# A change to a kernel

A Trainium2 kernel in raw Bass. Each change is traced through the code before it is run; then its result is given, and at the end why.

## The inputs

From the reference program:

~~~python
kernel_name = 'mk_metaformer_d1_conv_nhwc256_r4_3808c6'
~~~

The reference program's inputs, by name, type and shape:

~~~text
x: float32 [4, 32, 32, 64]
L0_conv_ln_g: float32 [64]
L0_conv_ln_b: float32 [64]
L0_conv_in_proj_w: float32 [256, 64]
L0_conv_conv_w: float32 [128, 4]
L0_conv_conv_b: float32 [128]
L0_conv_x_proj_w: float32 [36, 128]
L0_conv_dt_proj_w: float32 [128, 4]
L0_conv_dt_proj_b: float32 [128]
L0_conv_A_log: float32 [128, 16]
L0_conv_D: float32 [128]
L0_conv_out_proj_w: float32 [64, 128]
L0_conv_proj_w: float32 [64, 64]
L0_conv_proj_b: float32 [64]
L0_conv_skip_scale: float32 [1]
L0_ffn_gate_w: float32 [64, 8]
L0_ffn_gate_b: float32 [8]
L0_ffn_w1: float32 [8, 64, 256]
L0_ffn_b1: float32 [8, 256]
L0_ffn_w2: float32 [8, 256, 64]
L0_ffn_b2: float32 [8, 64]
~~~

## The kernel

This version passes the check below. Parts that the changes do not touch are left out, as marked.

~~~python
from contextlib import ExitStack
import concourse.bass as bass
from concourse import mybir
ALU = mybir.AluOpType
ACT = mybir.ActivationFunctionType
AX = mybir.AxisListType.X
F32 = mybir.dt.float32
BF16 = mybir.dt.bfloat16
I32 = mybir.dt.int32
P = 128
B, H, W, C = 4, 32, 32, 64
L = H * W
T = L // P
DI = 2 * C
N = 16
R = 4
TAPS = 4
HALF = 512
E, F = 8, 256
CAP = (B * L * 5 // 4 + E - 1) // E
ET = CAP // P
LN_C_EPS, LN_EPS = 1e-6, 1e-5
HX = C + E
CHUNKS = [(e, k0, k1) for e in range(E) for k0, k1 in ((0, 3), (3, ET))]
BLOCKS = 2 * E
BAR = 2.0 ** 100
R_RES, R_PRB, R_ID, ROW = C, 2 * C, 2 * C + 1, 2 * C + 2
LT = 2
LW = LT * P
UNITS = [(b, 0, T) for b in range(B - 1)] + [(B - 1, 0, T - LT), (B - 1, T - LT, LT)]
V = len(UNITS)
LAST, CARRY = V - 1, V - 2
NOWHERE = 1 << 20
CSLOTS = 4
class Chain:
    def __init__(self, eng, sem, turn, steps):
        self.eng, self.sem, self.base, self.steps, self.n = eng, sem, turn * steps, steps, 0
    def __call__(self, ins):
        self.n += 1
        assert self.n <= self.steps
        ins.then_inc(self.sem, 1)
        self.eng.wait_ge(self.sem, self.base + self.n)
    def end(self):
        assert self.n == self.steps, (self.n, self.steps)
def metaformer_layer(nc, x, ln_g, ln_b, in_proj_w, conv_w, conv_b, x_proj_w, dt_proj_w, dt_proj_b, A_log,
# ... lines 46 to 49 left out
    slots_dram = nc.dram_tensor("slots", (E * CAP, ROW), F32, kind="Internal").ap()
    bc_rows = nc.dram_tensor("bc_rows", (B, 2 * N, L), F32, kind="Internal").ap()
    with ExitStack() as ctx:
        def sb(name, shape, dt=F32):
            return ctx.enter_context(nc.sbuf_tensor(name, shape, dt))
        def sem(name):
            return ctx.enter_context(nc.semaphore(name))
        Bp = ctx.enter_context(nc.psum_tensor("Bp", [P, L], F32))
        Cp = ctx.enter_context(nc.psum_tensor("Cp", [P, L], F32))
        Yp = ctx.enter_context(nc.psum_tensor("Yp", [P, L], F32))
        M0 = ctx.enter_context(nc.psum_tensor("M0", [P, HALF], F32))
        M1 = ctx.enter_context(nc.psum_tensor("M1", [P, HALF], F32))
# ... lines 62 to 93 left out
        ggw = sb("ggw", [C, E])
# ... lines 95 to 108 left out
        PW = sb("PW", [C + 1, C])
# ... lines 110 to 129 left out
        bs = sb("bs", [P, 25, T])
        y2 = sb("y2", [P, T, C])
        sq = sb("sq", [P, T, C])
# ... lines 133 to 135 left out
        bT = sb("bT", [C + 1, L])
# ... lines 137 to 140 left out
        earlier = sb("earlier", [P, E, T], BF16)
# ... lines 142 to 145 left out
        def within(buf, start, *dims):
            size = 1
            for d in dims:
                size *= d
            flat = buf[:, :, :].rearrange("p a l -> p (a l)")[:, start:start + size]
            names = "abcd"[:len(dims)]
            if len(dims) == 1:
                return flat
            return flat.rearrange(f"p ({' '.join(names)}) -> p {' '.join(names)}",
                                  **{k: d for k, d in zip(names[1:], dims[1:])})
# ... lines 156 to 171 left out
        def four(buf):
            return buf.rearrange("p (n l) -> p n l", n=4)
# ... lines 174 to 187 left out
            sem, "dt_tr dt_ev dt_mm dt_ready g_half g_rel g_raw".split())
        n_sum, n_xm, n_sq, n_var, n_rstd, n_root, n_z = map(sem, "n_sum n_xm n_sq n_var n_rstd n_root n_z".split())
        (f_tr, f_top, f_mx, f_xcr, f_mz, f_zr, f_silu, f_gate, f_bc, f_row, f_dt, f_am, f_abs, f_exp, f_one, f_ln, f_sq, f_less, f_high, f_pick, f_delta, f_dus, f_du) = map(sem, (
             "f_tr f_top f_mx f_xcr f_mz f_zr f_silu f_gate f_bc f_row "
             "f_dt f_am f_abs f_exp f_one f_ln f_sq f_less f_high f_pick f_delta f_dus f_du").split())
        s_mul, s_dA, s_scan, s_pP, s_sum, s_hl = map(sem, "s_mul s_dA s_scan s_pP s_sum s_hl".split())
        (b_yg, b_op, b_sq, b_y2, b_var, b_rs, b_n2, b_tr, b_n2T, b_pr, b_t1, b_tr3, b_h3T, b_lg, b_cg, b_var3, b_rs3,
         b_lgt, b_h3, b_ld, b_ex, b_oh, b_base, b_acc, b_pos, b_prb, b_ids, b_idx, b_dve, b_dve2, b_dve3, b_res,
         b_sent) = map(sem, (
             "b_yg b_op b_sq b_y2 b_var b_rs b_n2 b_tr b_n2T b_pr b_t1 b_tr3 b_h3T b_lg b_cg b_var3 b_rs3 "
             "b_lgt b_h3 b_ld b_ex b_oh b_base b_acc b_pos b_prb b_ids b_idx b_dve b_dve2 b_dve3 b_res b_sent").split())
        fill_done, w1_zero, bars = sem("fill_done"), sem("w1_zero"), sem("bars")
        b_hx, d_tr, d_xT, d_up, d_hid, d_dn, d_dve, d_diff, d_fin, d_out = map(
            sem, "b_hx d_tr d_xT d_up d_hid d_dn d_dve d_diff d_fin d_out".split())
        e_in = [sem(f"e_in{e}") for e in range(E)]
        e_out = [sem(f"e_out{i}") for i in range(2)]
        e_zero, e_tr, e_xT, e_up, e_h0, e_h1, e_dn, e_y, e_yo, e_dve, e_diff = map(sem, (
            "e_zero e_tr e_xT e_up e_h0 e_h1 e_dn e_y e_yo e_dve e_diff").split())
        def at(buf, b):
            return buf[:, b % 2, :]
        def at_half(buf, b, q):
            return buf[:, b % 2, q * HALF:(q + 1) * HALF]
        def at_tiles(buf, b):
            return buf[:, bass.ds(b, 1), :, :].rearrange("p b t c -> p (b t) c")
        def over(col, n):
            return col.unsqueeze(2).broadcast_to([P, col.shape[1], n])
        def last(v):
            return v == LAST
        def mixer_bank(v):
            return Cp[:, 0:HALF] if last(v) else M0[:, :]
        def turn_bank(v, q):
            if last(v):
                return Yp[:, 0:HALF]
            return (M1, M0 if v == CARRY else M1)[q][:, :]
        def ring(q):
            return (N * LAST - 3 + q) % 3
        def span(v):
            return slice(UNITS[v][1] * P, (UNITS[v][1] + UNITS[v][2]) * P)
        HB = [slice(0, HALF), slice(HALF, L)]
        def whole(v):
            return UNITS[v][2] > T // 2
        def pieces(v):
            c = span(v)
            return [slice(max(c.start, h.start), min(c.stop, h.stop)) for h in HB if max(c.start, h.start) < min(c.stop, h.stop)]
        def quad(v, q):
            return max(0, min(4, UNITS[v][2] - 4 * q))
        def quads(v):
            return sum((UNITS[i][2] + 3) // 4 for i in range(v))
        def sent(v):
            return 16 + 16 * sum(UNITS[i][2] for i in range(v))
        def rows(v):
            return rows_[:, v % 2]
        def work(i, nt):
            return M0[:, i * T * E:i * T * E + nt * E].rearrange("p (t e) -> p t e", e=E)
        def column(i, nt):
            return M0[:, 6 * T * E + i * T:6 * T * E + i * T + nt]
        def tiles(psum, n, k=T):
            return psum.rearrange("p (t c) -> p t c", t=k)[:, :, 0:n]
        def bank(f, stage, q):
            if stage == "norm":
                return (M0, M1)[q][:, :]
            return (M1 if (stage, q) == ("conv", 0) else M0)[:, :]
        block = ctx.enter_context(nc.Block())
        @block.sync
        def _(sp):
            sp.dma_start(xs_in[:, 0], x_dram[0]).then_inc(x_first, 16)
            for dst, src in ((wi[:, :, :], in_proj_w.rearrange("(h p) c -> p h c", p=P)), (cw[:, :], conv_w)):
                sp.dma_start(dst, src).then_inc(w_first, 16)
            for dst, src in ((gcol[:, :], ln_g.unsqueeze(1)), (bcol[:, :], ln_b.unsqueeze(1)),
                             (cb[:, :], conv_b.unsqueeze(1))):
                sp.dma_start(dst, src).then_inc(w_cols, 16)
            for dst, src in ((dtw[:, :], dt_proj_w), (xdt[:, :], x_proj_w[0:R, :]),
                             (xbc[:, :], x_proj_w[R:R + 2 * N, :]), (dtb[:, :], dt_proj_b.unsqueeze(1))):
                sp.dma_start(dst, src).then_inc(w_dt, 16)
            sp.dma_start(xs_in[:, 1:B], x_dram[1:B].rearrange("b p t c -> p b t c")).then_inc(x_rest, 16)
            for dst, src in ((alog[:, :], A_log), (Dcol[:, :], D.unsqueeze(1)),
# ... lines 264 to 266 left out
                             (b1r[:, :], b1.rearrange("e (h f) -> (e h) f", h=2))):
                sp.dma_start(dst, src).then_inc(w_in, 16)
            def late():
                for dst, src in ((w1s[0:C, :, :], w1.rearrange("e c f -> c e f")),
                                 (w2s[:, :, :, :], w2.rearrange("e (h f) c -> f e h c", h=2)),
                                 (b2s[:, :, :], b2.unsqueeze(0).broadcast_to([P, E, C])), (b2z[C:HX, :], b2)):
                    sp.dma_start(dst, src).then_inc(late_in, 16)
            def store_rows(s):
                sp.wait_ge(f_row, 2 * s + 2)
                sp.dma_start(bc_rows[s], bcs[0:2 * N, s % 2, :]).then_inc(bc_stored, 16)
            def bring_B(v, n):
                k, b, c = N * v + n, UNITS[v][0], span(v)
                if k >= CSLOTS:
                    sp.wait_ge(s_mul, k - CSLOTS + 1)
                sp.dma_start(bsb[:, k % CSLOTS, c], bc_rows[b, n:n + 1, c].broadcast_to([P, c.stop - c.start])
                             ).then_inc(b_in[k % CSLOTS], 16)
            def bring_C(v, n):
                k, b, c = N * v + n, UNITS[v][0], span(v)
                if k >= CSLOTS:
                    sp.wait_ge(s_pP, k - CSLOTS + 1)
                sp.dma_start(csb[:, k % CSLOTS, c], bc_rows[b, N + n:N + n + 1, c].broadcast_to([P, c.stop - c.start])
                             ).then_inc(c_in[k % CSLOTS], 16)
            def store_residual(v):
                b, t0, nt = UNITS[v]
                sp.wait_ge(b_t1, v + 1)
                sp.dma_start(out_dram[b, :, t0:t0 + nt, :], rows(v)[:, 0:nt, R_RES:R_RES + C]).then_inc(b_res, 16)
            def bring_four(q, which):
                b, c = UNITS[LAST][0], span(LAST)
                dst, sems, r = ((rows_B[q], qb_in, 4 * q), (rows_C[q], qc_in, N + 4 * q))[which]
                sp.dma_start(dst, bc_rows[b, r:r + 4, c].unsqueeze(0).broadcast_to([P, 4, LW])).then_inc(sems[q], 16)
# ... lines 297 to 380 left out
            def scan(v, n):
                k, c = N * v + n, span(v)
                pool.wait_ge(c_in[k % CSLOTS], 16 * (k // CSLOTS + 1))
                pool.wait_ge(s_scan, k + 1)
                if k >= 4:
                    pool.wait_ge(s_sum, k - 3)
                po.tensor_tensor(prod[:, k % 4, c], h[:, k % 3, c], csb[:, k % CSLOTS, c], ALU.mult).then_inc(s_pP, 1)
            def front(f, n):
                if n == 10:
                    pool.wait_ge(f_ln, f + 1)
                    po.tensor_tensor(tabs[:, :], yt_free[:, :], tabs[:, :], ALU.subtract).then_inc(f_less, 1)
                if n == 11:
                    po.tensor_tensor(trel[:, :], trel[:, :], ex[:, :], ALU.add).then_inc(f_high, 1)
                if n == 13:
                    pool.wait_ge(f_pick, f + 1)
                    pool.wait_ge(f_high, f + 1)
                    if f >= 2:
                        pool.wait_ge(s_dA, N * (f - 1))
                    po.tensor_tensor(at(delta, f), trel[:, :], tabs[:, :], ALU.subtract).then_inc(f_delta, 1)
                if n == 14:
                    pool.wait_ge(f_delta, f + 1)
                    po.tensor_tensor(te[:, :], at(delta, f), at(u, f), ALU.mult).then_inc(f_dus, 1)
            def back(v, n):
                b, t0, nt = UNITS[v]
                if n == 13:
                    if v:
                        m = UNITS[v - 1][2]
                        pool.wait_ge(b_pos, v)
                        po.tensor_tensor(earlier[:, :, 0:m], earlier[:, :, 0:m], oh[:, :, 0:m], ALU.add).then_inc(b_acc, 1)
                    if not last(v):
                        if v >= 2:
                            pool.wait_ge(b_sent, sent(v - 1))
                        po.tensor_copy(rows(v)[:, 0:nt, R_ID:R_ID + 1].bitcast(I32),
                                       ids[:, b, t0:t0 + nt].unsqueeze(2)).then_inc(b_ids, 1)
            def scatter(v, t0, t1):
                if t0 == 0:
                    pool.wait_ge(b_sent, sent(v))
                pool.wait_ge(b_idx, v + 1)
                pool.wait_ge(b_h3, v + 1)
                pool.wait_ge(b_prb, v + 1)
                pool.wait_ge(b_ids, v + 1)
                for t in range(t0, t1):
                    po.indirect_dma_start(slots_dram[:, :], bass.IndirectOffsetOnAxis(ap=slot[:, v % 2, t:t + 1], axis=0),
                                          rows(v)[:, t, :], None, bounds_check=last_slot,
                                          oob_is_err=False).then_inc(b_sent, 16)
# ... lines 426 to 439 left out
            def products(p):
                k, w = N * LAST + 2 * p, slice(p % 2 * 2 * LW, (p % 2 + 1) * 2 * LW)
                buf = h[:, ring(p // 2), w]
                pool.wait_ge(qc_in[p // 2], 16)
                pool.wait_ge(s_scan, k + 2)
                po.tensor_tensor(buf, buf, rows_C[p // 2].rearrange("p n l -> p (n l)")[:, w], ALU.mult).then_inc(s_pP, 2)
# ... lines 446 to 466 left out
        def _(act):
            ac = nc.scalar
            def act_set():
                ac.preload_act_table_set("natural_log_exp_and_others")
            def front(f, n):
# ... lines 472 to 517 left out
                if n in (11, 12):
                    q = n - 11
                    act.wait_ge(f_mz, 2 * f + q + 1)
                    if f >= 2:
                        act.wait_ge(b_yg, f - 1)
                    ac.activation(at_half(sz, f, q), M0[:, :], ACT.Copy).then_inc(f_zr, 1)
                if n == 12 and f == B - 1:
                    act.drain()
# ... lines 526 to 531 left out
            def decay(v, n):
                k, c = N * v + n, span(v)
                if k >= 3:
                    act.wait_ge(s_scan, k - 2)
                ac.activation(dA[:, k % 3, c], at(delta, UNITS[v][0])[:, c], ACT.Exp, scale=aneg[:, n:n + 1]).then_inc(s_dA, 1)
            def decay_last(n):
                q = n // 4
                if q < 3:
                    act.wait_ge(s_scan, N * LAST - 2 + q)
                else:
                    act.wait_ge(s_scan, N * LAST + 4)
                ac.activation(dA[:, ring(q), n % 4 * LW:(n % 4 + 1) * LW], at(delta, B - 1)[:, span(LAST)], ACT.Exp,
                              scale=aneg[:, n:n + 1]).then_inc(s_dA, 1)
            def carry(n):
                k = N * CARRY + n
                act.wait_ge(s_scan, k + 1)
                ac.activation(hl[:, n:n + 1], h[:, k % 3, span(CARRY).stop - 1:span(CARRY).stop], ACT.Copy).then_inc(s_hl, 1)
            def inverse_root(o, nt):
                ac.activation(bs[:, o + 1, 0:nt], bs[:, o, 0:nt], ACT.Ln, scale=1.0 / C, bias=eps5[:, 0:1])
                act.drain()
                return ac.activation(bs[:, o + 2, 0:nt], bs[:, o + 1, 0:nt], ACT.Exp, scale=-0.5)
            def back(v, n):
                nt = UNITS[v][2]
                if n == 2:
                    act.wait_ge(b_op, v + 1)
                    ac.activation(sq[:, 0:nt, :], tiles(mixer_bank(v)[:, 0:nt * C], C, nt), ACT.Square).then_inc(b_sq, 1)
                    if v < CARRY:
                        ac.activation(y2[:, 0:nt, :], tiles(M0[:, 0:nt * C], C, nt), ACT.Copy).then_inc(b_y2, 1)
                if n == 3:
                    act.wait_ge(b_var, v + 1)
                    inverse_root(0, nt).then_inc(b_rs, 1)
                    if v < CARRY:
                        act.drain()
                        for t in range(nt):
                            ins = ac.activation(n2[:, t, 0:C], y2[:, t, :], ACT.Copy, scale=bs[:, 2, t:t + 1])
                        ins.then_inc(b_n2, 1)
                if n in (5, 6) and quad(v, n - 5):
                    q, w = n - 5, quad(v, n - 5) * P
                    act.wait_ge(b_tr, quads(v) + q + 1)
                    ac.activation(bT[:, q * HALF:q * HALF + w], turn_bank(v, q)[0:C + 1, 0:w], ACT.Copy).then_inc(b_n2T, 1)
                if n in (8, 9) and quad(v, n - 8):
                    q, w = n - 8, quad(v, n - 8) * P
                    act.wait_ge(b_tr3, quads(v) + q + 1)
                    ac.activation(bT[0:C, q * HALF:q * HALF + w], turn_bank(v, q)[0:C, 0:w], ACT.Copy).then_inc(b_h3T, 1)
                if n in (10, 11) and quad(v, n - 10):
                    q, m = n - 10, quad(v, n - 10)
                    act.wait_ge(b_lg, quads(v) + q + 1)
                    src = tiles(turn_bank(v, q)[:, 0:m * C], C, m)
                    ac.activation(sq[:, 4 * q:4 * q + m, :], src, ACT.Square)
                    ac.activation(cg[:, 4 * q:4 * q + m, :], src, ACT.Copy).then_inc(b_cg, 1)
                if n == 13:
                    act.wait_ge(b_var3, v + 1)
                    inverse_root(10, nt).then_inc(b_rs3, 1)
                if n == 14:
                    act.wait_ge(b_ld, v + 1)
                    ac.activation(lex[:, 0:nt, :], ld[:, 0:nt, :], ACT.Exp).then_inc(b_ex, 1)
                if n == 15 and not last(v):
                    act.wait_ge(b_oh, v + 1)
                    ac.activation(bs[:, 23, 0:nt], bs[:, 21, 0:nt], ACT.Copy, scale=-float(CAP),
                                  bias=float(E * CAP)).then_inc(b_base, 1)
                if n == (15 if v == CARRY else 13) and not last(v):
                    act.drain()
                    if v >= 2:
                        act.wait_ge(b_sent, sent(v - 1))
                    for t in range(nt):
                        ins = ac.activation(rows(v)[:, t, 0:C], cg[:, t, :], ACT.Copy, scale=bs[:, 12, t:t + 1])
                    ins.then_inc(b_h3, 1)
            act_set()
            act.wait_ge(n_xm, 1)
            ac.activation(squares[:, 0:T, :], fz[:, 0], ACT.Square).then_inc(n_sq, 1)
            act.wait_ge(n_var, 1)
            act.wait_ge(pool_init, 3)
# ... lines 604 to 631 left out
            ins.then_inc(f_ln, 1)
            ac.activation(te[:, :], ex[:, :], ACT.Square, scale=0.5 ** 0.5).then_inc(f_sq, 1)
            for q in range(2):
                act.wait_ge(f_mz, q + 1)
# ... lines 636 to 639 left out
            ac.activation(pwT[:, :], M0[0:C, 0:C], ACT.Copy)
            ac.activation(b1c[:, :], M0[:, C:C + 2 * E], ACT.Copy).then_inc(w_ev, 1)
            act.drain()
            ac.activation(aneg[:, :], aneg[:, :], ACT.Copy, scale=-1.0)
            act.drain()
            def other_roots():
                act.wait_ge(w_mm, 1)
                ac.activation(woT[:, :], M0[:, 128:192], ACT.Copy)
                ac.activation(ggw[:, :], M0[0:C, 192:192 + E], ACT.Copy)
                ac.activation(PW[:, :], M0[0:C + 1, 256:256 + C], ACT.Copy).then_inc(w_ready, 1)
                act.wait_ge(n_var, 2)
                ac.activation(fs[:, 3, T:B * T], fs[:, 2, T:B * T], ACT.Ln, scale=(1.0 + LN_EPS) / C, bias=in_eps[:, :])
                act.drain()
                ac.activation(fs[:, 5, T:B * T], fs[:, 3, T:B * T], ACT.Exp, scale=-0.5).then_inc(n_root, 1)
            for v in range(LAST):
# ... lines 655 to 658 left out
                    other_roots()
                for n in range(16):
                    if n + 2 < 16:
                        decay(v, n + 2)
                    if v == CARRY and n:
                        carry(n - 1)
                    if v and n < 8:
                        back(v - 1, n)
                    if v + 1 < B:
                        front(v + 1, n)
                    if v and n >= 8:
                        back(v - 1, n)
            for n in range(8):
                decay_last(n)
            carry(N - 1)
            for n in range(8, 12):
                decay_last(n)
            back(CARRY, 2)
            back(CARRY, 3)
            for n in range(12, N):
                decay_last(n)
            for n in (5, 6, 8, 9, 10, 11, 13, 14, 15):
                back(CARRY, n)
            def channels(i):
                e, k0, k1 = CHUNKS[i]
                act.wait_ge(e_tr, i + 1)
                if e >= 2:
                    act.wait_ge(e_up, 2 * (i - 3))
                ac.activation(xT[0:C, e % 2, k0 * P:k1 * P], Bp[0:C, 0:(k1 - k0) * P], ACT.Copy).then_inc(e_xT, 1)
            def hidden(i):
                e, k0, k1 = CHUNKS[i]
                c, w = slice(k0 * P, k1 * P), (k1 - k0) * P
                act.wait_ge(e_up, 2 * i + 1)
                if e >= 2:
                    act.wait_ge(e_dn, e - 1)
                ac.activation(h0[:, e % 2, c], Cp[:, 0:w], ACT.Relu, bias=b1c[:, 2 * e:2 * e + 1]).then_inc(e_h0, 1)
                act.wait_ge(e_up, 2 * i + 2)
                ac.activation(h1[:, e % 2, c], Cp[:, HALF:HALF + w], ACT.Relu,
                              bias=b1c[:, 2 * e + 1:2 * e + 2]).then_inc(e_h1, 1)
            def dense_hidden(j):
                act.wait_ge(d_up, j + 1)
                if j >= 2:
                    act.wait_ge(d_dn, j - 1)
                ac.activation(hid[:, j % 2, :], Yp[:, j % 2 * HALF:j % 2 * HALF + LW], ACT.Relu,
                              bias=b1c[:, j:j + 1]).then_inc(d_hid, 1)
            for n in (2, 3, 5, 8, 10, 13, 14):
                back(LAST, n)
            channels(0)
            for i in range(len(CHUNKS)):
                if i + 1 < len(CHUNKS):
                    channels(i + 1)
                hidden(i)
# ... lines 711 to 718 left out
        def _(pe):
            te_ = nc.tensor
            idn = ident[:, :]
            def idle(m):
                for _ in range(m):
                    te_.matmul(Bp[:, 0:HALF], idn, ident[:, :].unsqueeze(1).broadcast_to([P, 4, P]), start=True, stop=True)
            def front(f, n):
                if n == 0:
                    pe.wait_ge(n_z, 2)
                    pe.wait_ge(f_row, 2 * f)
                    if f >= 2:
                        pe.wait_ge(f_zr, 2 * f - 2)
                    if f >= 3:
                        pe.wait_ge(b_idx, f - 2)
                    for q in range(2):
                        for t in range(4):
                            ins = te_.transpose(bank(f, "norm", q)[0:C, t * P:(t + 1) * P], fz[:, f, 4 * q + t, :],
                                                idn)
                        ins.then_inc(f_tr, 1)
                if n in (2, 3):
                    q = n - 2
                    pe.wait_ge(f_top, 2 * f + q + 1)
                    if q == 1 and f >= 2:
                        pe.wait_ge(b_y2, f - 1)
                    dst = bank(f, "conv", q)
                    te_.matmul(dst, tapA[:, :], xnT[:, f % 3, q * HALF:(q + 1) * HALF], start=True, stop=False)
                    te_.matmul(dst, tapB[:, :], xnT[:, f % 3, 2 + q * HALF:2 + (q + 1) * HALF], start=False,
                               stop=True).then_inc(f_mx, 1)
                if n in (5, 6):
                    q = n - 5
                    if q == 0:
                        pe.wait_ge(f_silu, f + 1)
                    else:
                        pe.wait_ge(f_row, 2 * f + 1)
                    te_.matmul(bank(f, "rows", q), bcT[:, :, :].rearrange("p k r -> p (k r)"), at_half(u, f, q),
                               start=True, stop=True).then_inc(f_bc, 1)
                if n in (6, 7):
                    q = n - 6
                    if q == 0:
                        pe.wait_ge(f_row, 2 * f + 2)
                    else:
                        pe.wait_ge(f_am, 2 * f - 1)
                    te_.matmul(bank(f, "step", q), wdt[:, :], at_half(u, f, q), start=True, stop=True).then_inc(f_dt, 1)
                if n in (10, 11):
                    q = n - 10
                    if q == 0:
                        pe.wait_ge(f_am, 2 * f)
                    else:
                        pe.wait_ge(f_zr, 2 * f - 1)
                    te_.matmul(bank(f, "gate", q), wzT[:, :], xnT[0:C, f % 3, 3 + q * HALF:3 + (q + 1) * HALF], start=True,
                               stop=True).then_inc(f_mz, 1)
            def add_state(v, n):
                k, b = N * v + n, UNITS[v][0]
                if n == 0:
                    pe.wait_ge(b_yg, v)
                    pe.wait_ge(f_silu, b + 1)
                    for c in pieces(v):
                        te_.matmul(Yp[:, c], diagD[:, :], u[:, b % 2, c], start=True, stop=False,
                                   skip_group_check=True)
                pe.wait_ge(s_pP, k + 1)
                for c in pieces(v):
                    ins = te_.matmul(Yp[:, c], idn, prod[:, k % 4, c], start=False, stop=(n == 15),
                                     skip_group_check=True)
                ins.then_inc(s_sum, 1)
            def back(v, n):
                b, t0, nt = UNITS[v]
                if n == 1:
# ... lines 786 to 789 left out
                    for t in range(nt):
                        tok = 3 + (t0 + t) * P
                        te_.matmul(mixer_bank(v)[:, t * C:(t + 1) * C], xnT[0:C, b % 3, tok:tok + P], sk[:, :], start=(t == 0),
                                   stop=False, skip_group_check=True)
                    pe.wait_ge(b_yg, v + 1)
                    for t in range(nt):
                        tok = (t0 + t) * P
                        ins = te_.matmul(mixer_bank(v)[:, t * C:(t + 1) * C], yt[:, tok:tok + P], woT[:, :], start=False,
                                         stop=(t == nt - 1), skip_group_check=True)
                    ins.then_inc(b_op, 1)
                if n in (4, 5) and quad(v, n - 4):
                    q = n - 4
                    if q == 0:
                        pe.wait_ge(b_n2, v + 1)
                    elif v < CARRY:
                        pe.wait_ge(b_n2T, quads(v) + 1)
                    for t in range(quad(v, q)):
                        ins = te_.transpose(turn_bank(v, q)[0:C + 1, t * P:(t + 1) * P], n2[:, 4 * q + t, :], idn)
                    ins.then_inc(b_tr, 1)
                if n == 6:
                    if v < CARRY:
                        pe.wait_ge(b_n2T, quads(v + 1))
                    for t in range(nt):
                        if v >= CARRY and t % 4 == 0:
                            pe.wait_ge(b_n2T, quads(v) + t // 4 + 1)
                        ins = te_.matmul(turn_bank(v, 0)[:, t * C:(t + 1) * C], bT[:, t * P:(t + 1) * P], PW[:, :], start=True, stop=True)
                    ins.then_inc(b_pr, 1)
                if n in (8, 9) and quad(v, n - 8):
                    q = n - 8
                    if q == 0:
                        pe.wait_ge(b_t1, v + 1)
                    elif v < CARRY:
                        pe.wait_ge(b_h3T, quads(v) + 1)
                    for t in range(quad(v, q)):
                        ins = te_.transpose(turn_bank(v, q)[0:C, t * P:(t + 1) * P], rows(v)[:, 4 * q + t, R_RES:R_RES + C], idn)
                    ins.then_inc(b_tr3, 1)
                if n in (10, 11) and quad(v, n - 10):
                    q = n - 10
                    pe.wait_ge(b_h3T, quads(v + 1) if v < CARRY else quads(v) + q + 1)
                    if q == 1 and v < CARRY:
                        pe.wait_ge(b_cg, quads(v) + 1)
                    for t in range(quad(v, q)):
                        ins = te_.matmul(turn_bank(v, q)[:, t * C:(t + 1) * C], bT[0:C, (4 * q + t) * P:(4 * q + t + 1) * P],
                                         cen[:, :], start=True, stop=True)
                    ins.then_inc(b_lg, 1)
                if n == 12:
                    if v + 2 < B:
                        pe.wait_ge(f_zr, 2 * (v + 2))
                    if v == CARRY:
                        pe.wait_ge(b_cg, quads(v + 1))
                    if last(v):
                        pe.wait_ge(b_idx, v)
                    for t in range(nt):
                        ins = te_.matmul(M0[:, t * E:(t + 1) * E], bT[0:C, t * P:(t + 1) * P], ggw[:, :], start=True,
                                         stop=True)
                    ins.then_inc(b_lgt, 1)
                if n == 15:
                    pe.wait_ge(b_oh, v + 1)
                    rank = M1[:, T * E:2 * T * E].rearrange("p (e t) -> p e t", e=E)
                    te_.matmul(rank[:, :, 0:nt], tri[:, :], oh[:, :, 0:nt], start=True, stop=False, skip_group_check=True)
# ... lines 850 to 896 left out
            te_.transpose(M0[0:C, 0:C], pw[:, :], ident[0:C, 0:C])
            te_.transpose(M0[:, C:C + 2 * E], b1r[:, :], ident[0:2 * E, 0:2 * E]).then_inc(w_tr, 1)
            pe.wait_ge(w_fold, 1)
            pe.wait_ge(w_ev, 1)
            te_.matmul(M0[:, 128:192], wo[:, :], cen[:, :], start=True, stop=True)
            te_.matmul(M0[0:C, 192:192 + E], cen[:, :], gw[:, :], start=True, stop=True)
            te_.matmul(M0[0:C + 1, 256:256 + C], gfold[:, :], pwT[:, :], start=True, stop=False)
            te_.matmul(M0[0:C + 1, 256:256 + C], last1[:, :], pb[:, :], start=False, stop=True).then_inc(w_mm, 1)
            pe.wait_ge(w_ready, 1)
            for v in range(LAST):
                for n in range(16):
                    if v + 1 < B:
                        front(v + 1, n)
                        if n == 1:
                            pe.wait_ge(f_top, 2 * v + 4)
                        if n == 4:
                            pe.wait_ge(f_xcr, 2 * v + 1)
                    if n == 0 and v:
                        add_state(v - 1, 15)
                    if v:
                        back(v - 1, n)
                    if n:
                        add_state(v, n - 1)
            def turn(i):
                e, k0, k1 = CHUNKS[i]
                pe.wait_ge(e_in[e], 16)
                if i:
                    pe.wait_ge(e_xT, i)
                else:
                    pe.wait_ge(s_scan, N * V)
                for k in range(k0, k1):
                    ins = te_.transpose(Bp[0:C, (k - k0) * P:(k - k0 + 1) * P], xe[e][:, k, 0:C], idn)
                ins.then_inc(e_tr, 1)
            def up(i):
                e, k0, k1 = CHUNKS[i]
                pe.wait_ge(e_xT, i + 1)
                for k in range(2):
                    if i:
                        pe.wait_ge((e_h0, e_h1)[k], i)
                    else:
                        pe.wait_ge(s_mul, N * V)
                    te_.matmul(Cp[:, k * HALF:k * HALF + (k1 - k0) * P], w1s[:, e, k * P:(k + 1) * P],
                               xT[:, e % 2, k0 * P:k1 * P], start=True, stop=True).then_inc(e_up, 1)
            def down(e):
                pe.wait_ge(e_h0, 2 * e + 2)
                pe.wait_ge(e_h1, 2 * e + 2)
                if e:
                    pe.wait_ge(e_y, e)
                for k in range(ET):
                    for i, part in enumerate((h0, h1)):
                        ins = te_.matmul(Bp[:, HALF + k * C:HALF + (k + 1) * C], part[:, e % 2, k * P:(k + 1) * P],
                                         w2s[:, e, i, :], start=(i == 0), stop=(i == 1))
                ins.then_inc(e_dn, 1)
            def dense_turn():
                pe.wait_ge(b_hx, 1)
                pe.wait_ge(b_yg, V)
                for t in range(LT):
                    ins = te_.transpose(Yp[0:HX, HALF + t * P:HALF + (t + 1) * P], hx[:, t, :], idn)
                ins.then_inc(d_tr, 1)
            def dense_up(j):
                e, part = j // 2, j % 2
                if j < 2:
                    pe.wait_ge(d_xT, 1)
                else:
                    pe.wait_ge(d_hid, j - 1)
                te_.matmul(Yp[:, j % 2 * HALF:j % 2 * HALF + LW], w1s[0:HX, e, part * P:(part + 1) * P], hxT[0:HX, :], start=True,
                           stop=True).then_inc(d_up, 1)
            def dense_down(j):
                e, part = j // 2, j % 2
                if j == 0:
                    pe.wait_ge(b_idx, V)
                    for t in range(LT):
                        te_.matmul(M0[:, t * C:(t + 1) * C], hxT[0:HX, t * P:(t + 1) * P], b2z[0:HX, :], start=(t == 0),
                                   stop=False, skip_group_check=True)
                pe.wait_ge(d_hid, j + 1)
                for t in range(LT):
                    ins = te_.matmul(M0[:, t * C:(t + 1) * C], hid[:, j % 2, t * P:(t + 1) * P], w2s[:, e, part, :],
                                     start=False, stop=(j == BLOCKS - 1 and t == LT - 1), skip_group_check=True)
                ins.then_inc(d_dn, 1)
            def add_pair(p):
                k, c = N * LAST + 2 * p, span(LAST)
                if p == 0:
                    pe.wait_ge(b_yg, LAST)
                    te_.matmul(Yp[:, c], diagD[:, :], u[:, UNITS[LAST][0] % 2, c], start=True, stop=False,
                               skip_group_check=True)
                pe.wait_ge(s_pP, k + 2)
                for i in range(2):
                    ins = te_.matmul(Yp[:, c], idn, h[:, ring(p // 2), (p % 2 * 2 + i) * LW:(p % 2 * 2 + i + 1) * LW],
                                     start=False, stop=(p == 7 and i == 1), skip_group_check=True)
                ins.then_inc(s_sum, 2)
# ... lines 987 to 1031 left out
        def _(dve):
            ve = nc.vector
            X = mybir.AxisListType.X
            def front(f, n):
                if n == 12:
                    dve.wait_ge(f_less, f + 1)
                    dve.wait_ge(f_sq, f + 1)
                    ve.copy_predicated(tabs[:, :], small[:, :], te[:, :]).then_inc(f_pick, 1)
            def drive(v, n):
                k = N * v + n
                if k:
                    dve.wait_ge(s_scan, k)
                dve.wait_ge(b_in[k % CSLOTS], 16 * (k // CSLOTS + 1))
                ve.tensor_tensor(Bp[:, span(v)], Cp[:, span(v)], bsb[:, k % CSLOTS, span(v)], ALU.mult).then_inc(s_mul, 1)
            def drive_four(q):
                k, c = N * LAST + 4 * q, span(LAST)
                dve.wait_ge(s_scan, k)
                dve.wait_ge(qb_in[q], 16)
                ve.tensor_tensor(four(Bp[:, :]), Cp[:, c].unsqueeze(1).broadcast_to([P, 4, LW]), rows_B[q],
                                 ALU.mult).then_inc(s_mul, 4)
            def scan_last(n):
                k, q, w = N * LAST + n, n // 4, slice(n % 4 * LW, (n % 4 + 1) * LW)
                if n % 4 == 0:
                    if q < 3:
                        dve.wait_ge(s_pP, N * LAST - 2 + q)
                    else:
                        dve.wait_ge(s_sum, N * LAST + 4)
                    dve.wait_ge(s_mul, k + 4)
                dve.wait_ge(s_hl, max(n + 1, N - 2 + min(q, 2)))
                dve.wait_ge(s_dA, k + 1)
                ve.tensor_tensor_scan(h[:, ring(q), w], dA[:, ring(q), w], Bp[:, w], hl[:, n:n + 1], ALU.mult,
                                      ALU.add).then_inc(s_scan, 1)
            def scan(v, n):
                k, c = N * v + n, span(v)
                if k >= 3:
                    dve.wait_ge(s_pP, k - 2)
                if N * CARRY <= k - 3 < N * (CARRY + 1):
                    dve.wait_ge(s_hl, k - 3 - N * CARRY + 1)
                dve.wait_ge(s_mul, k + 1)
                dve.wait_ge(s_dA, k + 1)
                ve.tensor_tensor_scan(h[:, k % 3, c], dA[:, k % 3, c], Bp[:, c], 0.0, ALU.mult, ALU.add).then_inc(s_scan, 1)
                if n + 1 < 16:
                    drive(v, n + 1)
            def back(v, n):
                b, t0, nt = UNITS[v]
                c = span(v)
                if n == 0:
                    dve.wait_ge(s_sum, 16 * v + 16)
                    dve.wait_ge(f_gate, b + 1)
                    ve.tensor_tensor(yt[:, c], Yp[:, c], sz[:, b % 2, c], ALU.mult).then_inc(b_yg, 1)
                if n == 2:
                    dve.wait_ge(b_sq, v + 1)
                    ve.reduce_sum(bs[:, 0, 0:nt], sq[:, 0:nt, :], X).then_inc(b_var, 1)
                if n == 3 and v >= CARRY:
                    dve.wait_ge(b_rs, v + 1)
                    ve.tensor_tensor(n2[:, 0:nt, 0:C], tiles(mixer_bank(v)[:, 0:nt * C], C, nt), over(bs[:, 2, 0:nt], C),
                                     ALU.mult).then_inc(b_n2, 1)
                if n == 7:
                    dve.wait_ge(b_pr, v + 1)
                    if v >= 2:
                        dve.wait_ge(b_sent, sent(v - 1))
                        dve.wait_ge(b_res, 16 * (v - 1))
                    ve.tensor_tensor(rows(v)[:, 0:nt, R_RES:R_RES + C], tiles(turn_bank(v, 0)[:, 0:nt * C], C, nt),
                                     xs_in[:, b, t0:t0 + nt, :], ALU.add).then_inc(b_t1, 1)
                if n == 12:
                    dve.wait_ge(b_cg, quads(v + 1))
                    ve.reduce_sum(bs[:, 10, 0:nt], sq[:, 0:nt, :], X).then_inc(b_var3, 1)
                if n == 13:
                    link = Chain(dve, b_dve, v, 3)
                    dve.wait_ge(b_lgt, v + 1)
                    dve.wait_ge(b_rs3, v + 1)
                    link(ve.tensor_tensor(work(1, nt), work(0, nt), over(bs[:, 12, 0:nt], E), ALU.mult))
                    link(ve.tensor_tensor(work(2, nt), work(1, nt), gb[:, :].unsqueeze(1).broadcast_to([P, nt, E]), ALU.add))
                    link(ve.tensor_reduce(bs[:, 20, 0:nt], work(2, nt), X, ALU.max))
                    link.end()
                    ve.tensor_tensor(work(3, nt), work(2, nt), over(bs[:, 20, 0:nt], E), ALU.is_equal)
                    ve.tensor_tensor(ld[:, 0:nt, :], work(2, nt), over(bs[:, 20, 0:nt], E), ALU.subtract).then_inc(b_ld, 1)
                if n == 14:
                    link = Chain(dve, b_dve2, v, 2)
# ... lines 1111 to 1116 left out
                    ve.tensor_tensor(oh[:, :, 0:nt].rearrange("p e t -> p t e"), work(4, nt),
                                     over(bs[:, 21, 0:nt], E), ALU.is_equal).then_inc(b_oh, 1)
                    if last(v):
                        ve.tensor_tensor(hx[:, :, C:HX], work(4, nt), over(bs[:, 21, 0:nt], E), ALU.is_equal)
                        ve.tensor_tensor(hx[:, :, 0:C], cg[:, 0:nt, :], over(bs[:, 12, 0:nt], C),
                                         ALU.mult).then_inc(b_hx, 1)
                if n == 15:
                    link = Chain(dve, b_dve3, v, 5)
# ... lines 1125 to 1128 left out
                    else:
                        ve.reciprocal(rows(v)[:, 0:nt, R_PRB:R_PRB + 1], bs[:, 22, 0:nt].unsqueeze(2)).then_inc(b_prb, 1)
                    dve.wait_ge(b_pos, v + 1)
                    link(ve.tensor_tensor(work(5, nt), M1[:, T * E:2 * T * E].rearrange("p (e t) -> p t e", e=E)[:, 0:nt],
                                          oh[:, :, 0:nt].rearrange("p e t -> p t e"), ALU.mult))
                    link(ve.reduce_sum(column(0, nt), work(5, nt), X))
                    if last(v):
                        link(ve.tensor_scalar(bs[:, 24, 0:nt], column(0, nt), float(CAP), None, ALU.is_lt))
                        ve.tensor_tensor(bs[:, 23, 0:nt], bs[:, 24, 0:nt], bs[:, 19, 0:nt], ALU.mult).then_inc(b_idx, 1)
                        return
                    link(ve.tensor_scalar(bs[:, 24, 0:nt], column(0, nt), float(CAP), float(2 * E * CAP), ALU.is_ge, ALU.mult))
                    dve.wait_ge(b_base, v + 1)
                    link(ve.tensor_tensor(column(1, nt), column(0, nt), bs[:, 23, 0:nt], ALU.add))
                    link.end()
                    ve.tensor_tensor(slot[:, v % 2, 0:nt], column(1, nt), bs[:, 24, 0:nt], ALU.add).then_inc(b_idx, 1)
            ve.memset(w1s[C:P, :, :], 0.0).then_inc(w1_zero, 1)
            ve.memset(b2z[0:C, :], 0.0)
            x0, z0 = xs_in[:, 0], fz[:, 0]
            xr, zr = (buf[:, 1:B].rearrange("p b t c -> p (b t) c") for buf in (xs_in, fz))
            dve.wait_ge(x_first, 16)
            ve.reduce_sum(fs[:, 0, 0:T], x0, X).then_inc(n_sum, 1)
            dve.wait_ge(n_sum, 1)
            ve.scalar_tensor_tensor(z0, over(fs[:, 0, 0:T], C), -1.0 / C, x0, ALU.mult, ALU.add).then_inc(n_xm, 1)
            dve.wait_ge(n_sq, 1)
            ve.reduce_sum(fs[:, 2, 0:T], squares[:, 0:T, :], X).then_inc(n_var, 1)
            dve.wait_ge(n_rstd, 1)
            ve.tensor_tensor(z0, z0, over(fs[:, 5, 0:T], C), ALU.mult).then_inc(n_z, 1)
            dve.wait_ge(w_cols, 16 * 3)
            for q in range(2):
# ... lines 1158 to 1269 left out
_INS = ['x', 'L0_conv_ln_g', 'L0_conv_ln_b', 'L0_conv_in_proj_w', 'L0_conv_conv_w', 'L0_conv_conv_b',
# ... lines 1271 to 1273 left out
_OUTS = [((4, 32, 32, 64), 'float32')]
def kernel(**inputs):
# ... lines 1276 to 1281 left out
    for name in _INS:
        a = _np.ascontiguousarray(inputs[name])
        arrays[f"in_{name}_dram"] = a
        args.append(nc.dram_tensor(f"in_{name}_dram", a.shape, _mybir.dt.from_np(a.dtype), kind="ExternalInput").ap())
    for i, (shape, dtype) in enumerate(_OUTS):
        dt = _mybir.dt.from_np(_np.dtype(dtype))
        args.append(nc.dram_tensor(f"out_{i}_dram", shape, dt, kind="ExternalOutput").ap())
# ... lines 1289 to 1293 left out
~~~

## The check

Each version is built for the chip and then run in the instruction-level simulator with its race detector on. The run must end, and the outputs must be finite and agree with the reference within bounds. A version can fail by a data race, a semaphore race, a deadlock, NaN or inf, wrong values, a read of memory that it has not written, or a refusal by the build. The simulator fills memory that was never written with NaN and refuses most reads of bytes that still belong to an earlier tile.

## Change 1, to the kernel above

~~~diff
--- before.py
+++ after.py
@@ -191,10 +191,10 @@
              "f_tr f_top f_mx f_xcr f_mz f_zr f_silu f_gate f_bc f_row "
              "f_dt f_am f_abs f_exp f_one f_ln f_sq f_less f_high f_pick f_delta f_dus f_du").split())
         s_mul, s_dA, s_scan, s_pP, s_sum, s_hl = map(sem, "s_mul s_dA s_scan s_pP s_sum s_hl".split())
-        (b_yg, b_op, b_sq, b_y2, b_var, b_rs, b_n2, b_tr, b_n2T, b_pr, b_t1, b_tr3, b_h3T, b_lg, b_cg, b_var3, b_rs3,
+        (b_yg, b_op, b_sq, b_y2, b_rs, b_n2, b_tr, b_n2T, b_pr, b_t1, b_tr3, b_h3T, b_lg, b_cg, b_rs3,
          b_lgt, b_h3, b_ld, b_ex, b_oh, b_base, b_acc, b_pos, b_prb, b_ids, b_idx, b_dve, b_dve2, b_dve3, b_res,
          b_sent) = map(sem, (
-             "b_yg b_op b_sq b_y2 b_var b_rs b_n2 b_tr b_n2T b_pr b_t1 b_tr3 b_h3T b_lg b_cg b_var3 b_rs3 "
+             "b_yg b_op b_sq b_y2 b_rs b_n2 b_tr b_n2T b_pr b_t1 b_tr3 b_h3T b_lg b_cg b_rs3 "
              "b_lgt b_h3 b_ld b_ex b_oh b_base b_acc b_pos b_prb b_ids b_idx b_dve b_dve2 b_dve3 b_res b_sent").split())
         fill_done, w1_zero, bars = sem("fill_done"), sem("w1_zero"), sem("bars")
         b_hx, d_tr, d_xT, d_up, d_hid, d_dn, d_dve, d_diff, d_fin, d_out = map(
@@ -219,8 +219,18 @@
             if last(v):
                 return Yp[:, 0:HALF]
             return (M1, M0 if v == CARRY else M1)[q][:, :]
+        def products_bank(v, q, m):
+            if v < CARRY:
+                return M1[:, 4 * q * C:(4 * q + m) * C]
+            return turn_bank(v, q)[:, 0:m * C]
         def ring(q):
             return (N * LAST - 3 + q) % 3
+        def parts(v, n, first):
+            if v < CARRY:
+                return (0, 1) if n == first else ()
+            return (n - first,) if n in (first, first + 1) and quad(v, n - first) else ()
+        def logits(v, nt):
+            return (M1 if v < CARRY else M0)[:, 0:nt * E]
         def span(v):
             return slice(UNITS[v][1] * P, (UNITS[v][1] + UNITS[v][2]) * P)
         HB = [slice(0, HALF), slice(HALF, L)]
@@ -554,33 +564,39 @@
                 nt = UNITS[v][2]
                 if n == 2:
                     act.wait_ge(b_op, v + 1)
-                    ac.activation(sq[:, 0:nt, :], tiles(mixer_bank(v)[:, 0:nt * C], C, nt), ACT.Square).then_inc(b_sq, 1)
+                    for t in range(nt):
+                        ins = ac.activation(sq[:, t, :], mixer_bank(v)[:, t * C:(t + 1) * C], ACT.Square, accum_out=bs[:, 0, t:t + 1])
+                    ins.then_inc(b_sq, 1)
                     if v < CARRY:
                         ac.activation(y2[:, 0:nt, :], tiles(M0[:, 0:nt * C], C, nt), ACT.Copy).then_inc(b_y2, 1)
                 if n == 3:
-                    act.wait_ge(b_var, v + 1)
+                    act.wait_ge(b_sq, v + 1)
                     inverse_root(0, nt).then_inc(b_rs, 1)
                     if v < CARRY:
                         act.drain()
                         for t in range(nt):
                             ins = ac.activation(n2[:, t, 0:C], y2[:, t, :], ACT.Copy, scale=bs[:, 2, t:t + 1])
                         ins.then_inc(b_n2, 1)
-                if n in (5, 6) and quad(v, n - 5):
-                    q, w = n - 5, quad(v, n - 5) * P
+                for q in parts(v, n, 5):
+                    w = quad(v, q) * P
                     act.wait_ge(b_tr, quads(v) + q + 1)
                     ac.activation(bT[:, q * HALF:q * HALF + w], turn_bank(v, q)[0:C + 1, 0:w], ACT.Copy).then_inc(b_n2T, 1)
                 if n in (8, 9) and quad(v, n - 8):
                     q, w = n - 8, quad(v, n - 8) * P
                     act.wait_ge(b_tr3, quads(v) + q + 1)
                     ac.activation(bT[0:C, q * HALF:q * HALF + w], turn_bank(v, q)[0:C, 0:w], ACT.Copy).then_inc(b_h3T, 1)
-                if n in (10, 11) and quad(v, n - 10):
-                    q, m = n - 10, quad(v, n - 10)
-                    act.wait_ge(b_lg, quads(v) + q + 1)
-                    src = tiles(turn_bank(v, q)[:, 0:m * C], C, m)
-                    ac.activation(sq[:, 4 * q:4 * q + m, :], src, ACT.Square)
+                for q in (0, 1):
+                    if n != (10 if v < CARRY else 10 + q) or not quad(v, q):
+                        continue
+                    m = quad(v, q)
+                    if q == 0 or v >= CARRY:
+                        act.wait_ge(b_lg, quads(v) + q + 1)
+                    src = tiles(products_bank(v, q, m), C, m)
+                    for t in range(m):
+                        ac.activation(sq[:, 4 * q + t, :], src[:, t, :], ACT.Square, accum_out=bs[:, 10, 4 * q + t:4 * q + t + 1])
                     ac.activation(cg[:, 4 * q:4 * q + m, :], src, ACT.Copy).then_inc(b_cg, 1)
-                if n == 13:
-                    act.wait_ge(b_var3, v + 1)
+                if n == 12:
+                    act.wait_ge(b_cg, quads(v + 1))
                     inverse_root(10, nt).then_inc(b_rs3, 1)
                 if n == 14:
                     act.wait_ge(b_ld, v + 1)
@@ -662,11 +678,11 @@
                         decay(v, n + 2)
                     if v == CARRY and n:
                         carry(n - 1)
-                    if v and n < 8:
+                    if v and n != 8 and n < 10:
                         back(v - 1, n)
                     if v + 1 < B:
                         front(v + 1, n)
-                    if v and n >= 8:
+                    if v and (n == 8 or n >= 10):
                         back(v - 1, n)
             for n in range(8):
                 decay_last(n)
@@ -677,7 +693,7 @@
             back(CARRY, 3)
             for n in range(12, N):
                 decay_last(n)
-            for n in (5, 6, 8, 9, 10, 11, 13, 14, 15):
+            for n in (5, 6, 8, 9, 10, 11, 12, 14, 15):
                 back(CARRY, n)
             def channels(i):
                 e, k0, k1 = CHUNKS[i]
@@ -701,7 +717,7 @@
                     act.wait_ge(d_dn, j - 1)
                 ac.activation(hid[:, j % 2, :], Yp[:, j % 2 * HALF:j % 2 * HALF + LW], ACT.Relu,
                               bias=b1c[:, j:j + 1]).then_inc(d_hid, 1)
-            for n in (2, 3, 5, 8, 10, 13, 14):
+            for n in (2, 3, 5, 8, 10, 12, 14):
                 back(LAST, n)
             channels(0)
             for i in range(len(CHUNKS)):
@@ -823,24 +839,21 @@
                     for t in range(quad(v, q)):
                         ins = te_.transpose(turn_bank(v, q)[0:C, t * P:(t + 1) * P], rows(v)[:, 4 * q + t, R_RES:R_RES + C], idn)
                     ins.then_inc(b_tr3, 1)
-                if n in (10, 11) and quad(v, n - 10):
-                    q = n - 10
+                for q in parts(v, n, 10):
                     pe.wait_ge(b_h3T, quads(v + 1) if v < CARRY else quads(v) + q + 1)
-                    if q == 1 and v < CARRY:
-                        pe.wait_ge(b_cg, quads(v) + 1)
                     for t in range(quad(v, q)):
-                        ins = te_.matmul(turn_bank(v, q)[:, t * C:(t + 1) * C], bT[0:C, (4 * q + t) * P:(4 * q + t + 1) * P],
+                        ins = te_.matmul(products_bank(v, q, 4)[:, t * C:(t + 1) * C] if v < CARRY else
+                                         turn_bank(v, q)[:, t * C:(t + 1) * C],
+                                         bT[0:C, (4 * q + t) * P:(4 * q + t + 1) * P],
                                          cen[:, :], start=True, stop=True)
                     ins.then_inc(b_lg, 1)
                 if n == 12:
-                    if v + 2 < B:
-                        pe.wait_ge(f_zr, 2 * (v + 2))
-                    if v == CARRY:
+                    if v <= CARRY:
                         pe.wait_ge(b_cg, quads(v + 1))
                     if last(v):
                         pe.wait_ge(b_idx, v)
                     for t in range(nt):
-                        ins = te_.matmul(M0[:, t * E:(t + 1) * E], bT[0:C, t * P:(t + 1) * P], ggw[:, :], start=True,
+                        ins = te_.matmul(logits(v, nt)[:, t * E:(t + 1) * E], bT[0:C, t * P:(t + 1) * P], ggw[:, :], start=True,
                                          stop=True)
                     ins.then_inc(b_lgt, 1)
                 if n == 15:
@@ -905,6 +918,10 @@
             pe.wait_ge(w_ready, 1)
             for v in range(LAST):
                 for n in range(16):
+                    if n == 5:
+                        if v:
+                            back(v - 1, n)
+                        add_state(v, n - 1)
                     if v + 1 < B:
                         front(v + 1, n)
                         if n == 1:
@@ -913,6 +930,8 @@
                             pe.wait_ge(f_xcr, 2 * v + 1)
                     if n == 0 and v:
                         add_state(v - 1, 15)
+                    if n == 5:
+                        continue
                     if v:
                         back(v - 1, n)
                     if n:
@@ -1079,9 +1098,6 @@
                     dve.wait_ge(s_sum, 16 * v + 16)
                     dve.wait_ge(f_gate, b + 1)
                     ve.tensor_tensor(yt[:, c], Yp[:, c], sz[:, b % 2, c], ALU.mult).then_inc(b_yg, 1)
-                if n == 2:
-                    dve.wait_ge(b_sq, v + 1)
-                    ve.reduce_sum(bs[:, 0, 0:nt], sq[:, 0:nt, :], X).then_inc(b_var, 1)
                 if n == 3 and v >= CARRY:
                     dve.wait_ge(b_rs, v + 1)
                     ve.tensor_tensor(n2[:, 0:nt, 0:C], tiles(mixer_bank(v)[:, 0:nt * C], C, nt), over(bs[:, 2, 0:nt], C),
@@ -1093,14 +1109,14 @@
                         dve.wait_ge(b_res, 16 * (v - 1))
                     ve.tensor_tensor(rows(v)[:, 0:nt, R_RES:R_RES + C], tiles(turn_bank(v, 0)[:, 0:nt * C], C, nt),
                                      xs_in[:, b, t0:t0 + nt, :], ALU.add).then_inc(b_t1, 1)
-                if n == 12:
-                    dve.wait_ge(b_cg, quads(v + 1))
-                    ve.reduce_sum(bs[:, 10, 0:nt], sq[:, 0:nt, :], X).then_inc(b_var3, 1)
                 if n == 13:
                     link = Chain(dve, b_dve, v, 3)
                     dve.wait_ge(b_lgt, v + 1)
                     dve.wait_ge(b_rs3, v + 1)
-                    link(ve.tensor_tensor(work(1, nt), work(0, nt), over(bs[:, 12, 0:nt], E), ALU.mult))
+                    if v + 2 < B:
+                        dve.wait_ge(f_zr, 2 * (v + 2))
+                    link(ve.tensor_tensor(work(1, nt), logits(v, nt).rearrange("p (t e) -> p t e", e=E),
+                                          over(bs[:, 12, 0:nt], E), ALU.mult))
                     link(ve.tensor_tensor(work(2, nt), work(1, nt), gb[:, :].unsqueeze(1).broadcast_to([P, nt, E]), ALU.add))
                     link(ve.tensor_reduce(bs[:, 20, 0:nt], work(2, nt), X, ALU.max))
                     link.end()
~~~

### Trace

1. The hunks, in order.
- Semaphores: `b_var` and `b_var3` go.
- Helpers: `products_bank` (M1 columns 0:256 and 256:512 for v < CARRY), `parts` and `logits` (M1 for v < CARRY, else M0) are new.
- ACT `back` n=2: per-tile Square with `accum_out=bs[:, 0, t:t+1]`. n=3 waits `b_sq`.
- ACT n=5: both quads for v < CARRY. n=10: both quads, Square with accumulation into `bs[:, 10, ...]`. `inverse_root(10, nt)` moves to n=12.
- ACT loop: `back(v-1, 9)` moves before `front`. The tail lists use 12 in place of 13.
- PE `back` n=10: both quads in M1, and the `b_cg` wait between them goes. n=12: logits to `logits(v, nt)`, the `f_zr` wait goes, and `b_cg` is awaited for v <= CARRY.
- PE loop: at n=5 `back` and `add_state` precede `front`.
- DVE: both variance reductions go. n=13 waits `f_zr` and reads `logits`.

2. Units. T=8, B=4, so UNITS are (0,0,8), (1,0,8), (2,0,8), (3,0,6), (3,6,2). V=5, CARRY=3, LAST=4. `quads` gives 0, 2, 4, 6, 8, 9 for v=0..5. Units 0 to 2 take the new v < CARRY paths, in turns 1 to 3.

3. Are the removed sums still produced before use? At n=2 the last Square increments `b_sq`, and ACT waits `b_sq` at v+1 before Ln. The earlier Squares on the same strict-FIFO engine precede it. The destination `bs[:, 0, t:t+1]` is [P,1] for t=0..7. Its only printed reader is the following Ln, and `b_var` has no printed user left. At n=12 the wait on `b_cg` at `quads(v+1)` covers the copies issued after the accumulating Squares. Writers and waits match.

4. Does ACT n=5 deadlock against PE? In turn 1, PE does `back(0,4)`, setting `b_tr` to 1. ACT waits 1, copies and sets `b_n2T` to 1. PE `back(0,5)` waits `b_n2T` at `quads(0)+1` = 1, transposes into M1 and sets `b_tr` to 2. ACT q=1 waits 2. PE's `front(2,5)` needs `f_silu`, whose producer is not printed, but the new order puts `back(0,5)` ahead of it. `add_state(1,4)` needs the decay of n=4, issued by ACT at n=2. The cycle is closed off by the loop hunk. `continue` at n=5 also prevents a second `back` or `add_state`.

5. Does moving ACT `back(v-1,9)` stall? It waits `b_tr3` at quads+2. PE's `back(0,9)` waits `b_h3T` at 1, from ACT n=8 in the previous trip. PE `front` has nothing at n=8 or 9. Some ACT `front` lines are left out; the printed counts fit.

6. Products on PE, unit 0, n=10. `parts(0, 10, 10)` is (0, 1). For q=0 PE waits `b_h3T` at 2, so both evacuations of the h3 transposes are over. It writes M1[:, 0:256] in four matmuls, and `ins.then_inc(b_lg, 1)` stands inside the q loop, so `b_lg` becomes 1. For q=1 the wait is already met. Four more matmuls write M1[:, 256:512], and `b_lg` becomes 2. `products_bank(0,1,4)` is 256 columns, so the shapes fit. Each matmul is complete in itself with `start=True, stop=True`, so clearing the bank's written bits harms no sum.

7. Does ACT wait for both increments? For v=0, n=10, q=0: `if q == 0 or v >= CARRY` holds, and the wait is `b_lg >= quads(0)+0+1` = 1. The Squares then read M1[:, 0:256]. For q=1 the condition is false, because q is 1 and v < CARRY, so there is no wait. `src = tiles(products_bank(0,1,4), C, 4)` reads M1[:, 256:512]. The second increment, value 2, is never awaited before these reads.

8. Could another edge order the q=1 matmuls before the ACT reads? Between the `b_lg` wait and the q=1 reads ACT issues only four Squares and a Copy, with no wait. ACT's `front(2,10)` precedes this and its lines are left out. But the q=1 products on PE need `b_h3T` at 2 and come after PE's `front(2,10)`, whose `f_mz` increment therefore cannot cover them. The next increment PE makes after the products is `s_sum` in `add_state(1,9)`, and nothing printed on ACT waits on it here. ACT's own time on the first quad is duration, not order.

9. Even the q=0 reads conflict. When `b_lg` reaches 1, PE may go straight on to the q=1 matmuls, writing the same 2 KiB bank M1 on all quadrants that ACT reads. The removed PE wait on `b_cg` at `quads(v)+1` would have kept PE out of the bank until the first copy ended. The Trainium skill's PSUM page says that a TensorE write and a ScalarE access in one bank and quadrant at once are a collision, disjoint columns included. So columns 0:256 against 256:512 is no defence.

10. Units 1 and 2 repeat it. Unit 1 waits 3 while q=1 delivers 4; unit 2 waits 5 while q=1 delivers 6. CARRY waits 7 and 8 through `v >= CARRY`, with M1 and M0 as separate banks, and LAST waits 9. Those are sound.

11. Logits. PE n=12 waits `b_cg` at `quads(v+1)` before writing M1[:, 0:64], so the product reads are over. DVE n=13 waits `b_lgt`, and `f_zr` at 2(v+2) before its work tiles enter M0. For unit 0 that is 4, set by ACT's front for f=2 at n=12. The rank matmul at n=15 writes M1[:, 64:128] after `b_oh`, which follows the DVE reads of the logits. This part closes.

12. Build legality. `accum_out` is fp32 in SBUF, the Square output is [P,64] fp32, and PSUM is read by ACT and DVE only. No space grows. Nothing printed points to a refusal.

13. Forecast. The removed second wait on `b_lg` leaves ACT's reads of M1[:, 256:512] unordered with the q=1 matmuls, together with a same-bank overlap during the first quad. It is first met at unit 0, in turn 1, n=10. Stale values could follow, but the race detector should meet the unordered accesses first. No deadlock or earlier fault showed. A data race is expected.

Verdict before the run: it fails with a data race (chance of passing: 5 in 100).

### Result

The version failed with a data race.

~~~text
PsumBankConflict: PSUM bank conflict (core 0): Activation READ(M1) and the earlier PE WRITE(M1) both use PSUM bank 7, partitions 0-31, and nothing orders them: the earlier instruction is PE instruction #171 and engine Activation is only synchronized with PE instructions through #167.
Prior Instruction I-2052 :  PE Matmult out=[dt.float32@M1_set+448:[[512, 128], [1, 64]]] in=[dt.float32@cen_set:[[64, 64], [1, 64]], dt.float32@bT_set+896:[[1024, 64], [1, 128]]] start_tensor_calc=True stop_tensor_calc=True tile_size=(64, 128) tile_position=(0, 0)  update:S[b_lg]++1
Current Instruction I-1229 : ACT Activation wait:S[b_lg]>=1 out=[dt.float32@sq_set:[[512, 128], [1, 64]], dt.float32@bs_set+80:[[200, 128], [1, 1]]] in=[dt.float32@M1_set:[[512, 128], [1, 64]], 0, 1, 0] func=ActivationFunctionType.Square 
~~~

## Trying a fix

Steps 7 and 9 found it. ACT's first Square (`M1` offset 0, `bs` offset 80) waits `b_lg` >= 1, covering PE through #167; #171 writes `M1` offset 448. Unit 0 must await 2, units 1 and 2 await 4 and 6, before either quad's reads.

~~~diff
--- before.py
+++ after.py
@@ -590,6 +590,5 @@
                         continue
                     m = quad(v, q)
-                    if q == 0 or v >= CARRY:
-                        act.wait_ge(b_lg, quads(v) + q + 1)
+                    act.wait_ge(b_lg, quads(v + 1) if v < CARRY else quads(v) + q + 1)
                     src = tiles(products_bank(v, q, m), C, m)
                     for t in range(m):
~~~

All eight product matmuls of units 0 to 2 now precede ACT's first read of `M1`. PE needs only `b_h3T` at `quads(v + 1)` for both quads, already supplied by ACT's n=8 and n=9, so the stronger wait adds no cycle. Logits still wait for both `b_cg` counts. CARRY and LAST keep their waits. The remaining risk is an ordering fault in the moved logits or a left-out line. Chance of passing: 90 in 100.

The patched version passed the check.

The run confirms that awaiting `quads(v + 1)` on `b_lg` orders both quads' reads after both quads' writes, in the simulator only, as the patched version was not run on a chip. The patch cures the fault. It gives up only the illegal overlap of the first quad's reads with the second quad's matmuls. Restoring both PE's `b_cg` wait and ACT's own wait for the second `b_lg` increment was another way, at the cost of the back-to-back products; PE's wait alone would leave the second quad's reads unordered with its matmuls.

## Why change 1 failed

The rule that decides the case comes from the Trainium skill's PSUM page: two engines in one bank and quadrant must be ordered, even on disjoint columns. Before the change, each quad's `b_lg` wait and PE's `b_cg` wait made the engines take turns in M1.

A chip is exposed too: the page measures a TensorE write overlapping a ScalarE read as an error, with mostly wrong data for the reader.

The trace in hindsight. The forecast was right, and step 9 decided it: the race detector stopped at a first-quad read against a second-quad write. Steps 7 and 8 hold as well; they describe the companion gap, the second quad's reads, which the message does not name and which the patched version closes with the same wait. Steps 5 and 8 leaned on ACT `front` lines that are left out; the pass supports the deadlock check of step 5 in the simulator only.

To carry over. When two products that used to take turns in a PSUM bank are issued back to back into disjoint columns of it, check that a reader on another engine is ordered with every write to that bank in the quadrants it reads, not just with the write to its own columns: either the reader waits for the last of those writes, or the later write waits for the reader.
